# A change to a kernel

A Trainium2 kernel in raw Bass. Each change is traced through the code before it is run; then its result is given, and at the end why.

## The inputs

The reference program's inputs, by name, type and shape:

~~~text
x: float32 [2, 1024, 512]
ctx_1024: float32 [2, 2048, 512]
g_xattn: float32 [1]
g_ffn: float32 [1]
L0_xattn_cos: float32 [2048, 32]
L0_xattn_sin: float32 [2048, 32]
L0_xattn_ln_lat_g: float32 [512]
L0_xattn_ln_lat_b: float32 [512]
L0_xattn_ln_ctx_g: float32 [512]
L0_xattn_ln_ctx_b: float32 [512]
L0_xattn_Wq: float32 [512, 1024]
L0_xattn_Wkv: float32 [512, 2048]
L0_xattn_Wo: float32 [1024, 512]
L0_xattn_bo: float32 [512]
L0_ffn_rhs: float32 [512, 512]
~~~

## The kernel

This version passes the check below. Parts that the changes do not touch are left out, as marked.

~~~python
from contextlib import ExitStack
import concourse.bass as bass
from concourse import mybir
F32 = mybir.dt.float32
F32R = mybir.dt.float32r
BF16 = mybir.dt.bfloat16
ALU = mybir.AluOpType
ACT = mybir.ActivationFunctionType
AX = mybir.AxisListType
P = 128
BATCH = 2
NQ = 1024
NS = 2048
DIM = 512
HEADS = 16
DHEAD = 64
HALF = DHEAD // 2
INNER = HEADS * DHEAD
KT = DIM // P
CH = 512
CT = CH // P
QCH = BATCH * NQ // CH
CCH = BATCH * NS // CH
QUADS = HEADS // 4
PAIRS = HEADS // 2
# ... lines 26 to 31 stand in the diff
CLIP_HIGH = 59874.14171519782
INT8_MAX = 127.0
ROUND = 12582912.0
def flamingo_kernel(
    nc: bass.Bass,
    x: bass.AP,
    context: bass.AP,
    g_xattn: bass.AP,
    g_ffn: bass.AP,
    cos_t: bass.AP,
    sin_t: bass.AP,
    affines: bass.AP,
    wq: bass.AP,
    wkv: bass.AP,
    wo: bass.AP,
    bo: bass.AP,
    rhs_t: bass.AP,
    out: bass.AP,
):
# ... lines 51 to 58 stand in the diff
        ident = sb("ident", [P, P])
        ident_bf = sb("ident_bf", [P, P], BF16)
        ones = sb("ones", [P, P])
        eps_col = sb("eps_col", [P, 1])
        gates = sb("gates", [P, 2])
        gate_tanh = sb("gate_tanh", [P, 2])
        with ExitStack() as early:
# ... lines 66 to 68 left out
            tok = esb("tok", [P, KT, CH])
        k_st = [sb("k_st0", [P, 2, NS], F32R)]
        q_st = [sb("q_st0", [P, 2, NQ], F32R)]
        v_st = [sb("v_st0", [P, STEPS, P])]
        o_raw = sb("o_raw", [P, NQ])
        o_out = sb("o_out", [P, NQ])
        kqv_in = [sem(f"kqv_in{i}") for i in range(2)]
        v_stored = [sem(f"v_stored{i}") for i in range(CT)]
        def load_pair(sp, slot, b, quad, j, pair):
            for a in range(2):
                for part in range(2):
                    for half in range(2):
                        row = a * DHEAD + half * HALF
                        sp.dma_start(k_st[slot][row:row + HALF, part, :].bitcast(F32),
                                     k_scr[b, quad, 2 * part + half, bass.ds((j + a) * HALF, HALF), :]
                                     ).then_inc(kqv_in[slot], 16)
            sp.dma_start(q_st[slot][:, :, :].bitcast(F32),
                         q_scr[b, bass.ds(pair * P, P), :, :]).then_inc(kqv_in[slot], 16)
            sp.dma_start(v_st[slot][:, :, :],
                         v_scr[bass.ds(b * NS, NS), bass.ds(pair * P, P)].rearrange("(t p) d -> p t d", p=P)
                         ).then_inc(kqv_in[slot], 16)
        with ExitStack() as stage:
            projections(nc, stage, x, context, cos_t, sin_t, affines, wq, wkv, q_scr, k_scr, v_scr,
                        ident, ident_bf, ones, eps_col, g_xattn, g_ffn, gates, gate_tanh, w_stage, raw, tok, load_pair,
                        v_stored)
        with ExitStack() as scratch:
# ... lines 95 to 97 left out
            diag = ssb("diag", [P, KT, P])
            bo_row = ssb("bo_row", [P, DIM])
        late = Late(sb, sem, o_raw, o_out)
        ends = PairEnds(late, sum_scr, rec_scr, o_scr)
        with ExitStack() as stage:
            attention(nc, stage, load_pair, k_st, q_st, v_st, kqv_in, v_stored, late, ends, gate_tanh, wo, bo, rhs_t,
                      rhs_raw, rhs_int, diag, bo_row, o_scr, ident, ident_bf, ones)
        with ExitStack() as stage:
            output(nc, stage, x, o_scr, out, late, ends, gate_tanh, ident_bf, eps_col)
class Late:
    def __init__(self, sb, sem, o_raw, o_out):
        self.o_in = sb("o_in", [P, 2, OT, P])
        self.o_hi = sb("o_hi", [P, 2, OT, P], F32R)
        self.wo_hi = sb("wo_hi", [P, OT, DIM], F32R)
        self.wo_lo = sb("wo_lo", [P, OT, DIM], F32R)
        self.rhs_qt = sb("rhs_qt", [P, KT, DIM], BF16)
        self.scale_row = sb("scale_row", [P, DIM])
        self.bo_gated = sb("bo_gated", [P, DIM])
# ... lines 116 to 179 stand in the diff
    def sb(name, shape, dt=F32):
        return ctx.enter_context(nc.sbuf_tensor(name, shape, dt))
    def ps(name, shape, dt=F32):
        return ctx.enter_context(nc.psum_tensor(name, shape, dt))
    def sem(name):
        return ctx.enter_context(nc.semaphore(name))
    return sb, ps, sem
def split_product(pe, acc, stationary, moving, waits=((), (), ())):
    terms = [(s, m) for a, b in ((0, 0), (1, 0), (0, 1))
             for s, m in zip(stationary[a], moving[b], strict=True)]
    for n, (s, m) in enumerate(terms):
# ... lines 191 to 193 left out
        last = pe.matmul(acc, s, m, start=(n == 0), stop=(n == len(terms) - 1))
    return last
def projections(nc, ctx, x, context, cos_t, sin_t, affines, wq, wkv, q_scr, k_scr, v_scr,
                ident, ident_bf, ones, eps_col, g_xattn, g_ffn, gates, gate_tanh, w_stage, raw, tok, load_pair,
                v_stored):
    sb, ps, sem = tools(nc, ctx)
# ... lines 200 to 207 left out
    tok_hi = sb("tok_hi", [P, 2, KT, CH], F32R)
    tok_lo = sb("tok_lo", [P, 2, KT, CH], F32R)
    wkv_hi = sb("wkv_hi", [P, KT, 2 * INNER], F32R)
    QSLOT = 4
    with ExitStack() as latents_only:
# ... lines 213 to 215 left out
        q_hi = lsb("q_hi", [P, QSLOT, CH], F32R)
# ... lines 217 to 250 left out
    CHUNK = (slice(0, CT), moments_made, meanvar_made, std_made, rstd_made, normed)
# ... lines 252 to 281 left out
    def slot_read(eng, n):
        if isinstance(n, int) and n < 2:
            return
        if isinstance(n, int) and n < QCH + 2:
            eng.wait_ge(q_summed, MT * (n - 1))
        else:
            eng.wait_ge(k_summed, QUADS * (n - QCH - 1))
    block = ctx.enter_context(nc.Block())
    @block.sync
    def _(sp):
# ... lines 292 to 295 left out
        def load_rope(c, slot, s0):
            if not isinstance(c, int) or c >= 2:
                sp.wait_ge(k_rotated, 2 * QUADS * (c - 1))
            for f, table in enumerate((cos_t, sin_t)):
                for j in range(4):
                    sp.dma_start(rope[j * HALF:(j + 1) * HALF, slot, f, :],
                                 table[:, bass.ds(s0, CH)]).then_inc(rope_in[slot], 16)
        def load_stage(w):
# ... lines 304 to 310 left out
            if w < 2:
                for k in range(2):
                    row = (2 * w + k) * P
                    sp.dma_start(w_stage[:, s, k * INNER:(k + 1) * INNER], wq[row:row + P, :]).then_inc(stage_in[s], 16)
            else:
                row = (w - 2) * P
                for k in range(2):
                    sp.dma_start(w_stage[:, s, k * INNER:(k + 1) * INNER],
                                 wkv[row:row + P, k * INNER:(k + 1) * INNER]).then_inc(stage_in[s], 16)
# ... lines 320 to 348 left out
        def store_v(c, t, tok0):
            sp.wait_ge(v_copied, CT * c + t + 1)
            sp.dma_start(v_scr[bass.ds(tok0 + t * P, P), :], v_out[:, t, :]).then_inc(v_stored[t], 16)
        def store_k(c, quad, b, s0, part):
# ... lines 353 to 355 left out
            for half in range(2):
                sp.dma_start(k_scr[b, quad, 2 * part + half, :, bass.ds(s0, CH)],
                             t[:, s, half, :].bitcast(F32)).then_inc(k_stored[s], 16)
        def context_chunk(c, slot, ahead, order=IN_TURN):
            b, s0, tok0 = sp.snap(c // 4), sp.snap((c % 4) * CH), sp.snap(c * CH)
            for what, j in order:
# ... lines 362 to 367 left out
                before = order[order.index(("v", j)) - 1]
# ... lines 369 to 393 left out
    def _(pool):
        pool.memset(ident[:, :], 0.0).then_inc(consts_set, 1)
        pool.memset(ident_bf[:, :], 0.0).then_inc(consts_set, 1)
        pool.memset(ones[:, :], 1.0).then_inc(consts_set, 1)
# ... lines 398 to 414 left out
    def _(act):
        def split_weight(w):
# ... lines 417 to 419 left out
            act.activation(dst, w_stage[:, s, :], ACT.Copy).then_inc(w_hi_made, 1)
        def sqrt(p, part=CHUNK):
# ... lines 422 to 424 left out
        def affine(n):
# ... lines 426 to 428 left out
            for k in range(KT):
                act.wait_ge(turned, KT * n + k + 1)
                act.activation(tok[:, k, :], turn_ps[:, k, :], ACT.Identity, bias=gains[:, which + 1, k:k + 1],
                               scale=gains[:, which, k:k + 1]).then_inc(affine_made, 1)
        act.dma_start(gates[:, 0:1], g_xattn.broadcast_to((P, 1))).then_inc(gates_in, 16)
        act.dma_start(gates[:, 1:2], g_ffn.broadcast_to((P, 1))).then_inc(gates_in, 16)
# ... lines 435 to 446 left out
        for n in range(QCH):
            for m in range(MT):
# ... lines 449 to 452 left out
                act.activation(q_hi[:, g % QSLOT, :], proj_ps[:, g % 4, :], ACT.Copy).then_inc(q_hi_made, 1)
# ... lines 454 to 463 left out
        def context_chunk(c, slot, ahead, order=IN_TURN):
            if ahead:
                sqrt(last_pass(c + QCH + 1))
            for what, j in order:
                if what == "k":
# ... lines 469 to 475 left out
                    act.activation(k_raw[:, j % 2, :, :], banks(what, j, order), ACT.Copy).then_inc(k_copied, 1)
# ... lines 477 to 480 left out
                act.activation(v_out[:, j, :], banks(what, j, order), ACT.Copy).then_inc(v_copied, 1)
# ... lines 482 to 490 left out
    def _(dve):
        def measure(n, slot, p, again, part=CHUNK):
# ... lines 493 to 499 left out
            for t in range(CT)[tiles]:
                last = dve.bn_stats(moments[:, t, :], raw[:, slot, t, :])
            last.then_inc(moments_made, 1)
            dve.wait_ge(moments_made, p + 1)
            dve.memset(spacer[:, :], 0.0)
            for t in range(CT)[tiles]:
                last = dve.bn_aggr(meanvar[:, t, :], moments[:, t, :])
            last.then_inc(meanvar_made, 1)
        def chunk_turn(n):
            return n // 2 + 1
        def normalise(slot, p, part=CHUNK):
            tiles, _, _, std_made, rstd_made, normed = part
            dve.wait_ge(std_made, p + 1)
            dve.reciprocal(rstd[:, tiles], std[:, tiles]).then_inc(rstd_made, 1)
            dve.wait_ge(rstd_made, p + 1)
            for t in range(CT)[tiles]:
                last = dve.tensor_scalar(raw[:, slot, t, :], raw[:, slot, t, :], meanvar[:, t, 0:1],
                                         rstd[:, t:t + 1], ALU.subtract, ALU.mult)
            last.then_inc(normed, 1)
        def tok_split(n, slot):
            slot_read(dve, n)
            for half in range(2):
                rows = slice(half * KT // 2, (half + 1) * KT // 2)
                dve.wait_ge(affine_made, KT * n + rows.stop)
                last = dve.tensor_copy(tok_hi[:, slot, rows, :], tok[:, rows, :])
            last.then_inc(tok_hi_made, 1)
# ... lines 526 to 554 left out
        def context_chunk(c, slot, ahead):
# ... lines 556 to 559 left out
            for j in range(QUADS):
# ... lines 561 to 563 left out
                for f, made in ((0, k_cos), (1, k_sin)):
                    last = dve.tensor_tensor(made[:, :, :], k_raw[:, s, :, :],
                                             rope[:, slot, f:f + 1, :].broadcast_to((P, 2, CH)), ALU.mult)
                last.then_inc(k_turning, 1)
# ... lines 568 to 571 left out
                dve.tensor_tensor(k_rot[:, s, 1, :], k_cos[:, 1, :], k_sin[:, 0, :], ALU.add).then_inc(k_rotated, 1)
# ... lines 573 to 589 left out
    def _(pe):
        def turn(n, slot):
# ... lines 592 to 598 left out
            for k in range(KT):
                if not isinstance(n, int) or n >= 1:
                    pe.wait_ge(affine_made, KT * (n - 1) + k + 1)
                for t in range(FRONT_TILES if parted else 0, CT):
                    last = pe.transpose(turn_ps[:, k, t * P:(t + 1) * P], raw[:, slot, t, k * P:(k + 1) * P],
                                        ident[:, :])
                last.then_inc(turned, 1)
# ... lines 606 to 608 left out
        for n in range(QCH):
            slot = n % 2
            for m in range(MT):
# ... lines 612 to 614 left out
                last = split_product(
# ... lines 616 to 619 left out
                last.then_inc(q_summed, 1)
                if m == (4 if n == 0 else 3):
                    turn(n + 1, 1 - slot)
        pe.wait_ge(w_hi_made, 6)
        pe.wait_ge(wkv_lo_made, 4)
        def context_chunk(c, slot, ahead, order=IN_TURN):
            for what, j in order:
                if what == "k":
                    if order is K_AHEAD and j == 3:
                        pe.wait_ge(affine_made, KT * (QCH + CCH))
                    elif not (isinstance(c, int) and c == 0 and j == 0):
                        pe.wait_ge(k_copied, QUADS * c + j)
                    for half in range(2):
                        if isinstance(c, int) and c == 0 and j == 0:
                            pe.wait_ge(q_lo_made, QCH * MT - 1 + half)
                        cols = (2 * j + half) * P
                        last = split_product(
                            pe, banks(what, j, order)[:, half, :],
                            [[w[:, k, cols:cols + P] for k in range(KT)] for w in (wkv_hi, wkv_lo)],
                            [[t[:, slot, k, :] for k in range(KT)] for t in (tok_hi, tok_lo)],
                            [[(tok_hi_made, c + QCH + 1)], [], [(tok_lo_made, c + QCH + 1)]])
                    last.then_inc(k_summed, 1)
                    continue
                if not (isinstance(c, int) and c == 0 and j == 0) and not (order is K_AHEAD and j == 3):
                    pe.wait_ge(v_copied, CT * c + j)
                for half in range(2):
                    cols = INNER + half * CH
                    last = split_product(
                        pe, banks(what, j, order)[:, half, :],
                        [[t[:, slot, k, j * P:(j + 1) * P] for k in range(KT)] for t in (tok_hi, tok_lo)],
                        [[w[:, k, cols:cols + CH] for k in range(KT)] for w in (wkv_hi, wkv_lo)])
                last.then_inc(v_summed, 1)
                if j == 1 and ahead:
                    turn(c + QCH + 1, 1 - slot)
        context_chunk(0, 0, True)
        with pe.Fori(0, CCH // 2 - 1) as i:
            for slot in (1, 0):
                context_chunk(2 * i + 2 - slot, slot, True)
        context_chunk(CCH - 1, 1, False, K_AHEAD)
# ... lines 659 to 678 stand in the diff
    clipped = sem("clipped")
    added = sem("added")
    valued = sem("valued")
    summed = sem("summed")
    bo_in = sem("bo_in")
# ... lines 684 to 688 left out
    diag_made = sem("diag_made")
    rhs_turned = sem("rhs_turned")
    rhs_copied = sem("rhs_copied")
    row_made = sem("row_made")
    row_copied = sem("row_copied")
# ... lines 694 to 700 stand in the diff
        body(0, 0)
        body(1, 1)
        with eng.Fori(1, ALLPAIRS // 2 - 1) as i:
            for slot in range(2):
                body(2 * i + slot, slot)
        body(ALLPAIRS - 2, 0)
        body(ALLPAIRS - 1, 1)
    block = ctx.enter_context(nc.Block())
    @block.sync
    def _(sp):
# ... lines 711 to 718 stand in the diff
        sp.dma_start(rhs_raw[:, :, :], rhs_t.rearrange("(t p) k -> p t k", p=P)).then_inc(rhs_in, 16)
        for w in range(WO_PIECES):
            if w == 1:
                load(1, 1, 0, 1)
            if w:
                sp.wait_ge(wo_lo_made, w)
# ... lines 725 to 858 stand in the diff
            if k in (3, 5, 7, 9):
                t = (k - 3) // 2
                if t == 0:
                    dve.wait_ge(rhs_in, 16)
                dve.tensor_reduce(rhs_amax[:, t:t + 1], rhs_raw[:, t, :], AX.X, ALU.max,
                                  apply_absolute_value=True).then_inc(rhs_step, 1)
            if k == 11:
                dve.wait_ge(rhs_step, KT)
                dve.tensor_scalar(rhs_scale[:, :], rhs_amax[:, :], 1e-12, 1.0 / INT8_MAX, ALU.max,
                                  ALU.mult).then_inc(rhs_step, 1)
                dve.wait_ge(rhs_step, KT + 1)
                dve.reciprocal(rhs_inv[:, :], rhs_scale[:, :]).then_inc(rhs_step, 1)
            if k in range(12, 12 + 3 * KT):
                op, t = divmod(k - 12, KT)
                row = rhs_raw[:, t, :]
                dve.wait_ge(rhs_step, KT + 2 if op == 0 else KT + 3 + (op - 1) * KT + t)
                if op == 0:
                    made = dve.tensor_scalar(row, row, rhs_inv[:, t:t + 1], ROUND, ALU.mult, ALU.add)
                elif op == 1:
                    made = dve.tensor_scalar(row, row, ROUND + INT8_MAX, ROUND - INT8_MAX, ALU.min, ALU.max)
# ... lines 879 to 910 stand in the diff
        pool.wait_ge(bo_in, 16)
        pool.tensor_scalar(late.bo_gated[:, :], bo_row[:, :], gate_tanh[:, 0:1], None, ALU.mult)
        for w in range(WO_PIECES):
            rows = slice(2 * w, 2 * w + 2)
            pool.wait_ge(wo_hi_made, w + 1)
            pool.tensor_tensor(late.wo_lo[:, rows, :], wo_raw[:, :, :], late.wo_hi[:, rows, :].bitcast(F32),
                               ALU.subtract).then_inc(wo_lo_made, 1)
def output(nc, ctx, x, o_scr, out, late, ends, gate_tanh, ident_bf, eps_col):
    sb, ps, sem = tools(nc, ctx)
    TILES = BATCH * NQ // P
    TPB = NQ // P
    DEPTH = 5
    PEELED = TPB
    LAST = ALLPAIRS - 1
# ... lines 925 to 965 left out
    def first(t, k=1):
        return isinstance(t, int) and t < k
    def is_last(t):
        return isinstance(t, int) and t == TILES - 1
    def there(t):
        return not isinstance(t, int) or 0 <= t < TILES
    def all_turns(eng, turn):
        for t in range(PEELED):
            turn(t, [(t - k) % 2 for k in range(DEPTH + 1)])
        with eng.Fori(PEELED // 2, TILES // 2) as i:
            for j in range(2):
                turn(2 * i + j, [(j - k) % 2 for k in range(DEPTH + 1)])
        for t in range(TILES, TILES + DEPTH):
            turn(t, [(t - k) % 2 for k in range(DEPTH + 1)])
    def mid_slot(eng, t):
        return t % 4 if isinstance(t, int) else eng.snap(t % 4)
    block = ctx.enter_context(nc.Block())
    @block.sync
    def _(sp):
        def load_x(t, s, row):
            if not first(t, 2):
                sp.wait_ge(biased, t - 1)
            sp.dma_start(x_in[:, s, :], x[bass.ds(row, P), :]).then_inc(x_loaded[s], 16)
        def turn(t, slots):
            b, col, row = sp.snap(t // TPB), sp.snap((t % TPB) * P), sp.snap((t - 1) * P)
            s = slots[0]
            if there(t) and not first(t, 2):
                sp.wait_ge(o_lo_made, t - 1)
                sp.dma_start(late.o_in[:, s, :, :],
                             o_scr[b, :, bass.ds(col, P)].rearrange("(k p) n -> p k n", p=P)
# ... lines 996 to 1007 stand in the diff
    @block.tensor
    def _(pe):
        def turn(t, slots):
            terms = []
            if there(t - 1):
                s = slots[1]
                pe.wait_ge(late.o_hi_made, t)
                if not first(t - 1, 2):
# ... lines 1016 to 1018 left out
            def attend(part):
                for n in part:
                    last = pe.matmul(wo_ps[:, slots[1], :], *terms[n], start=(n == 0), stop=(n == 3 * OT - 1))
                return last
            if terms:
                attend(range(0, 2 * OT))
            if there(t - 3):
                s = slots[3]
                pe.wait_ge(int_made, t - 2)
                if not first(t - 3, 2):
                    pe.wait_ge(qt_copied, t - 4)
                for k in range(KT):
                    last = pe.transpose(turn_ps[:, s, k, :], y_int[:, s, k * P:(k + 1) * P], ident_bf[:, :])
                last.then_inc(int_turned, 1)
# ... lines 1033 to 1035 left out
            if there(t - 3):
                pe.wait_ge(qt_copied, t - 2)
                if not first(t - 3, 2):
                    pe.wait_ge(z_made, t - 4)
                for k in range(KT):
                    last = pe.matmul(ffn_ps[:, s, :], y_qt[:, s, k, :], late.rhs_qt[:, k, :],
                                     start=(k == 0), stop=(k == KT - 1))
                last.then_inc(multiplied, 1)
        all_turns(pe, turn)
    @block.scalar
    def _(act):
        def turn(t, slots):
            if there(t) and not first(t):
# ... lines 1049 to 1052 left out
                act.activation(late.o_hi[:, s, :, :], late.o_in[:, s, :, :], ACT.Copy).then_inc(late.o_hi_made, 1)
# ... lines 1054 to 1057 left out
            if there(t - 3):
# ... lines 1059 to 1062 left out
                act.activation(y_qt[:, s, :, :], turn_ps[:, s, 0:KT, :], ACT.Copy).then_inc(qt_copied, 1)
            if there(t - 5):
                s = slots[5]
                row = act.snap((t - 5) * P)
# ... lines 1067 to 1072 left out
    def _(dve):
        def measure(t, slots):
# ... lines 1075 to 1079 left out
            dve.scalar_tensor_tensor(out=x_mid[:, s4, :], in0=wo_ps[:, s, :], scalar=gate_tanh[:, 0:1],
                                     in1=x_bias[:, s, :], op0=ALU.mult, op1=ALU.add).then_inc(mid_made, 1)
# ... lines 1082 to 1087 left out
        def finish(t, slots):
            s, s4 = slots[4], mid_slot(dve, t - 4)
            dve.wait_ge(multiplied, t - 3)
            if not first(t - 4, 2):
                dve.wait_ge(res_made, t - 5)
            dve.scalar_tensor_tensor(out=z[:, s, :], in0=ffn_ps[:, s, :], scalar=lgate[:, s4, :],
                                     in1=late.scale_row[:, :], op0=ALU.mult, op1=ALU.mult).then_inc(z_made, 1)
        def quantise(t, slots):
# ... lines 1096 to 1098 left out
            dve.reciprocal(rstd[:, :], std[:, s, :]).then_inc(chain, 1)
# ... lines 1100 to 1108 left out
            dve.reciprocal(linv[:, :], lscale[:, :]).then_inc(chain, 1)
            dve.wait_ge(chain, base + 6)
            dve.tensor_scalar(y_round[:, :], y[:, :], linv[:, 0:1], ROUND, ALU.mult, ALU.add).then_inc(chain, 1)
# ... lines 1112 to 1114 left out
            dve.wait_ge(chain, base + 8)
            if not first(t - 2, 2):
                dve.wait_ge(int_turned, t - 3)
            dve.tensor_scalar(y_int[:, s, :], y_clip[:, :], ROUND, None, ALU.subtract).then_inc(int_made, 1)
        def turn(t, slots):
# ... lines 1120 to 1126 stand in the diff
            if there(t - 2):
                quantise(t, slots)
            if ending:
                finish(t, slots)
        all_turns(dve, turn)
    @block.gpsimd
    def _(pool):
        def turn(t, slots):
# ... lines 1135 to 1139 left out
            if there(t - 1):
                s = slots[1]
                pool.wait_ge(x_loaded[s], 16 * ((t - 1) // 2 + 1))
                if not first(t - 1, 2):
                    pool.wait_ge(mid_made, t - 2)
                pool.tensor_tensor(x_bias[:, s, :], x_in[:, s, :], late.bo_gated[:, :], ALU.add).then_inc(biased, 1)
            if there(t - 4):
                s, s4 = slots[4], mid_slot(pool, t - 4)
                pool.wait_ge(z_made, t - 3)
                if not first(t - 4, 2) and not is_last(t - 4):
                    pool.wait_ge(res_stored[s], 16 * ((t - 4) // 2))
                pool.tensor_tensor(last_res[:, :] if is_last(t - 4) else res[:, s, :], z[:, s, :], x_mid[:, s4, :],
                                   ALU.add).then_inc(res_made, 1)
            if isinstance(t, int) and t == 5:
                for half in range(2):
                    ends.normalise(pool, LAST, half)
        all_turns(pool, turn)
# ... lines 1157 to 1188 left out
~~~

## The check

Each version is built for the chip and then run in the instruction-level simulator with its race detector on. The run must end, and the outputs must be finite and agree with the reference within bounds. A version can fail by a data race, a semaphore race, a deadlock, NaN or inf, wrong values, a read of memory that it has not written, or a refusal by the build. The simulator fills memory that was never written with NaN and refuses most reads of bytes that still belong to an earlier tile. The race detector takes semaphore waits and drains, with what follows from them, as order. Queue order serves between TensorE's matmuls and transposes, except in the row-tile case below; on another engine it does not order a compute instruction's write after an earlier compute instruction's read, whatever the distance. It also counts as data races, when nothing orders them, two engines on one PSUM bank and 32-partition quadrant, reads included; two matmuls from different row tiles of one tiling mode into one bank and quadrant; and two Pool instructions in which different Q7 cores both read or both write the same 16 partitions, the cores being counted from each operand's start partition. A wait on an engine's compute instruction covers its earlier compute instructions. Most reads of SBUF or PSUM bytes last written under another tensor's name are refused, padding included.

## Change 1, to the kernel above

~~~diff
--- before.py
+++ after.py
@@ -26,6 +26,7 @@
 ALLPAIRS = BATCH * PAIRS
 STEPS = NS // P
 OT = INNER // P
+SUM_ROWS = P // 4
 EPS = 1e-5
 SCALE = DHEAD**-0.5
 CLIP_LOW = 1.670170079024566e-05
@@ -51,8 +52,8 @@
     q_scr = nc.dram_tensor("q_scr", (BATCH, INNER, 2, NQ), F32, kind="Internal").ap()
     k_scr = nc.dram_tensor("k_scr", (BATCH, QUADS, 4, P, NS), F32, kind="Internal").ap()
     v_scr = nc.dram_tensor("v_scr", (BATCH * NS, INNER), F32, kind="Internal").ap()
-    sum_scr = nc.dram_tensor("sum_scr", (ALLPAIRS, 2, NQ), F32, kind="Internal").ap()
-    rec_scr = nc.dram_tensor("rec_scr", (ALLPAIRS, 2, NQ), F32, kind="Internal").ap()
+    sum_scr = nc.dram_tensor("sum_scr", (ALLPAIRS, 2, 4, CH), F32, kind="Internal").ap()
+    rec_scr = nc.dram_tensor("rec_scr", (ALLPAIRS, 2, 2, CH), F32, kind="Internal").ap()
     o_scr = nc.dram_tensor("o_scr", (BATCH, INNER, NQ), F32, kind="Internal").ap()
     with ExitStack() as ctx:
         sb, _, sem = tools(nc, ctx)
@@ -116,64 +117,68 @@
         self.o_raw = o_raw
         self.o_out = o_out
         self.recip = sb("recip", [P, NQ])
-        self.sum_row = sb("sum_row", [P, NQ])
-        self.sum_sq = sb("sum_sq", [P, 2, NQ // P])
-        self.rec_sq = sb("rec_sq", [P, 2, NQ // P])
+        self.sum_row = sb("sum_row", [P, CH])
+        self.sum_sq = sb("sum_sq", [P, 2, 4, CH // P])
+        self.sum_both = sb("sum_both", [P, 2, 2, CH // P])
+        self.rec_sq = sb("rec_sq", [P, 2, 2, CH // P])
         self.o_loaded = [sem(f"o_loaded{i}") for i in range(2)]
         self.o_hi_made = sem("o_hi_made3")
         self.sum_copied = sem("sum_copied")
         self.sum_stored = sem("sum_stored")
         self.sum_in = sem("sum_in")
+        self.sum_joined = sem("sum_joined")
         self.rec_made = sem("rec_made")
         self.rec_stored = sem("rec_stored")
         self.rec_in = sem("rec_in")
         self.o_copied = sem("o_copied")
         self.o_made = sem("o_made")
-        self.o_stored = sem("o_stored")
+        self.o_stored = [sem(f"o_stored{i}") for i in range(2)]
 class PairEnds:
     def __init__(self, late, sum_scr, rec_scr, o_scr):
         self.late, self.sum_scr, self.rec_scr, self.o_scr = late, sum_scr, rec_scr, o_scr
-    def store_sums(self, sp, n):
+    def store_sums(self, sp, n, half):
         late = self.late
-        sp.wait_ge(late.sum_copied, n + 1)
-        sp.dma_start(self.sum_scr[n], late.sum_row[0:P:DHEAD, :]).then_inc(late.sum_stored, 16)
-    def load_sums(self, sp, n):
+        sp.wait_ge(late.sum_copied, 2 * n + half + 1)
+        sp.dma_start(self.sum_scr[n, half], late.sum_row[0:P:SUM_ROWS, :]).then_inc(late.sum_stored, 16)
+    def load_sums(self, sp, n, half):
         late = self.late
-        sp.wait_ge(late.sum_stored, 16 * (n + 1))
-        sp.dma_start(late.sum_sq[:, :, :], self.sum_scr[n].rearrange("a (p j) -> p a j", p=P)
+        sp.wait_ge(late.sum_stored, 16 * (2 * n + half + 1))
+        sp.dma_start(late.sum_sq[:, half, :, :], self.sum_scr[n, half].rearrange("g (p j) -> p g j", p=P)
                      ).then_inc(late.sum_in, 16)
-    def store_reciprocals(self, sp, n):
+    def store_reciprocals(self, sp, n, half):
         late = self.late
-        sp.wait_ge(late.rec_made, n + 1)
-        sp.dma_start(self.rec_scr[n].rearrange("a (p j) -> p a j", p=P), late.rec_sq[:, :, :]
+        sp.wait_ge(late.rec_made, 2 * n + half + 1)
+        sp.dma_start(self.rec_scr[n, half].rearrange("a (p j) -> p a j", p=P), late.rec_sq[:, half, :, :]
                      ).then_inc(late.rec_stored, 16)
-    def load_reciprocals(self, sp, n):
+    def load_reciprocals(self, sp, n, half):
         late = self.late
-        sp.wait_ge(late.rec_stored, 16 * (n + 1))
+        sp.wait_ge(late.rec_stored, 16 * (2 * n + half + 1))
         for a in range(2):
-            sp.dma_start(late.recip[a * DHEAD:(a + 1) * DHEAD, :],
-                         self.rec_scr[n, a:a + 1, :].broadcast_to((DHEAD, NQ))).then_inc(late.rec_in, 16)
-    def fetch_reciprocals(self, sp, n):
-        for step in (self.store_sums, self.load_sums, self.store_reciprocals, self.load_reciprocals):
-            step(sp, n)
-    def store_output(self, sp, n, b, pair):
+            sp.dma_start(late.recip[a * DHEAD:(a + 1) * DHEAD, half * CH:(half + 1) * CH],
+                         self.rec_scr[n, half, a:a + 1, :].broadcast_to((DHEAD, CH))).then_inc(late.rec_in, 16)
+    def store_output(self, sp, n, half, b, pair):
         late = self.late
-        sp.wait_ge(late.o_made, 2 * (n + 1))
-        sp.dma_start(self.o_scr[b, bass.ds(pair * P, P), :], late.o_out[:, :]).then_inc(late.o_stored, 16)
-    def reciprocals(self, dve, n):
+        cols = slice(half * CH, (half + 1) * CH)
+        sp.wait_ge(late.o_made, 2 * n + half + 1)
+        sp.dma_start(self.o_scr[b, bass.ds(pair * P, P), cols], late.o_out[:, cols]
+                     ).then_inc(late.o_stored[half], 16)
+    def reciprocals(self, dve, n, half):
         late = self.late
-        dve.wait_ge(late.sum_in, 16 * (n + 1))
+        turn = 2 * n + half
+        dve.wait_ge(late.sum_in, 16 * (turn + 1))
+        dve.tensor_tensor(late.sum_both[:, half, :, :], late.sum_sq[:, half, 0:2, :], late.sum_sq[:, half, 2:4, :],
+                          ALU.add).then_inc(late.sum_joined, 1)
+        dve.wait_ge(late.sum_joined, turn + 1)
         if not isinstance(n, int) or n >= 1:
-            dve.wait_ge(late.rec_stored, 16 * n)
-        dve.reciprocal(late.rec_sq[:, :, :], late.sum_sq[:, :, :]).then_inc(late.rec_made, 1)
+            dve.wait_ge(late.rec_stored, 16 * (turn - 1))
+        dve.reciprocal(late.rec_sq[:, half, :, :], late.sum_both[:, half, :, :]).then_inc(late.rec_made, 1)
     def normalise(self, eng, n, half):
         late = self.late
-        cols = slice(half * NQ // 2, (half + 1) * NQ // 2)
-        if half == 0:
-            eng.wait_ge(late.rec_in, 32 * (n + 1))
-            eng.wait_ge(late.o_copied, n + 1)
-            if not isinstance(n, int) or n >= 1:
-                eng.wait_ge(late.o_stored, 16 * n)
+        cols = slice(half * CH, (half + 1) * CH)
+        eng.wait_ge(late.rec_in, 32 * (2 * n + half + 1))
+        eng.wait_ge(late.o_copied, 2 * n + half + 1)
+        if not isinstance(n, int) or n >= 1:
+            eng.wait_ge(late.o_stored[half], 16 * n)
         eng.tensor_tensor(late.o_out[:, cols], late.o_raw[:, cols], late.recip[:, cols], ALU.mult
                           ).then_inc(late.o_made, 1)
 def tools(nc, ctx):
@@ -659,20 +664,25 @@
 def attention(nc, ctx, load_pair, k_st, q_st, v_st, kqv_in, v_stored, late, ends, gate_tanh, wo, bo, rhs_t,
               rhs_raw, rhs_int, diag, bo_row, o_scr, ident, ident_bf, ones):
     sb, ps, sem = tools(nc, ctx)
-    PSLOT = 4
+    BATCH_UNITS = 4
+    UNITS = 2 * STEPS
+    BATCHES = UNITS // BATCH_UNITS
+    HALF_BATCHES = BATCHES // 2
+    BANKS = 3
+    ADDS = 2 * HALF_BATCHES - 1
     k_st.append(sb("k_st1", [P, 2, NS], F32R))
     q_st.append(sb("q_st1", [P, 2, NQ], F32R))
     v_st.append(sb("v_st1", [P, STEPS, P]))
-    prob = sb("prob", [P, PSLOT, 2, NQ])
-    prob_sum = sb("prob_sum", [P, 2, 2, NQ])
+    prob = sb("prob", [P, 2, BATCH_UNITS, 2 * CH])
+    prob_sum = sb("prob_sum", [P, 2, 2, 2, CH])
     wo_raw = sb("wo_raw", [P, 2, DIM])
     rhs_amax = sb("rhs_amax", [P, KT])
     rhs_scale = sb("rhs_scale", [P, KT])
     rhs_inv = sb("rhs_inv", [P, KT])
-    score_ps = ps("score_ps", [P, 2, 2, NQ // 2])
-    value_ps = ps("value_ps", [P, NQ])
-    sum_ps = ps("sum_ps", [P, NQ])
-    rhs_ps = sum_ps[:, :].bitcast(BF16).rearrange("p (k t c) -> p k t c", k=KT, t=KT)
+    score_ps = ps("score_ps", [P, BANKS, 2, CH])
+    value_ps = ps("value_ps", [P, CH])
+    sum_ps = ps("sum_ps", [P, CH])
+    rhs_ps = sum_ps[:, :].bitcast(BF16).rearrange("p (k t c) -> p k t c", k=KT // 2, t=KT)
     row_ps = sum_ps[:, 0:DIM]
     scored = sem("scored")
     exped = sem("exped")
@@ -694,7 +704,7 @@
     KQV = 16 * 10
     TERMS = ((0, 0), (1, 0), (0, 1))
     WO_PIECES = OT // 2
-    WO_STEPS = (3, 9, 11, 13)
+    WO_BATCHES = (1, 3, 4, 5)
     def first(n, k=1):
         return isinstance(n, int) and n < k
     def all_pairs(eng, body):
@@ -711,8 +721,22 @@
         def load(n, slot, b, pair):
             quad, j = sp.snap(pair // 2), sp.snap((pair % 2) * 2)
             if not first(n, 2):
-                sp.wait_ge(valued, STEPS * (n - 1))
+                sp.wait_ge(valued, BATCHES * (n - 1))
             load_pair(sp, slot, b, quad, j, pair)
+        def after(n, where, before, loading=None):
+            ends.store_sums(sp, n, 0)
+            ends.load_sums(sp, n, 0)
+            if before is not None:
+                ends.store_output(sp, n - 1, 1, *before)
+            ends.store_reciprocals(sp, n, 0)
+            ends.load_reciprocals(sp, n, 0)
+            if loading is not None:
+                load(n + 2, *loading)
+            ends.store_sums(sp, n, 1)
+            ends.load_sums(sp, n, 1)
+            ends.store_output(sp, n, 0, *where)
+            ends.store_reciprocals(sp, n, 1)
+            ends.load_reciprocals(sp, n, 1)
         for s in range(CT):
             sp.wait_ge(v_stored[s], 16 * CCH)
         sp.dma_start(bo_row[:, :], bo.broadcast_to((P, DIM))).then_inc(bo_in, 16)
@@ -725,134 +749,150 @@
             sp.dma_start(wo_raw[:, :, :],
                          wo[2 * w * P:(2 * w + 2) * P, :].rearrange("(t p) n -> p t n", p=P)).then_inc(wo_in, 16)
         for n in range(2):
-            load(n + 2, n, 0, n + 2)
-            ends.fetch_reciprocals(sp, n)
-            ends.store_output(sp, n, 0, n)
+            after(n, (0, n), (0, n - 1) if n else None, (n, 0, n + 2))
         with sp.Fori(1, ALLPAIRS // 2 - 1) as i:
             for slot in range(2):
                 n = 2 * i + slot
-                load(n + 2, slot, sp.snap((n + 2) // PAIRS), sp.snap((n + 2) % PAIRS))
-                ends.fetch_reciprocals(sp, n)
-                ends.store_output(sp, n, sp.snap(n // PAIRS), sp.snap(n % PAIRS))
-        sp.wait_ge(late.o_stored, 16 * (ALLPAIRS - 2))
+                here, last, ahead = [(sp.snap((n + d) // PAIRS), sp.snap((n + d) % PAIRS)) for d in (0, -1, 2)]
+                after(n, here, last, (slot,) + ahead)
+        n = ALLPAIRS - 2
+        after(n, (BATCH - 1, PAIRS - 2), (BATCH - 1, PAIRS - 3))
+        for half in range(2):
+            sp.wait_ge(late.o_stored[half], 16 * PAIRS)
         for t in range(2):
             sp.dma_start(late.o_in[:, t, :, :],
                          o_scr[0, :, t * P:(t + 1) * P].rearrange("(k p) n -> p k n", p=P)).then_inc(late.o_loaded[t], 16)
-        ends.fetch_reciprocals(sp, ALLPAIRS - 2)
-        ends.store_output(sp, ALLPAIRS - 2, BATCH - 1, PAIRS - 2)
+        ends.store_sums(sp, n + 1, 0)
+        ends.load_sums(sp, n + 1, 0)
+        ends.store_output(sp, n, 1, BATCH - 1, PAIRS - 2)
     @block.tensor
     def _(pe):
-        def scores(n, slot, s):
-            if s == 0:
+        def scores(n, slot, b):
+            if b == 0:
                 pe.wait_ge(kqv_in[slot], KQV * (n // 2 + 1))
-            for half in range(2):
-                g = 2 * (STEPS * n + s) + half
-                if not (first(n) and s == 0):
-                    pe.wait_ge(exped, g - 1)
-                cols = slice(half * 512, (half + 1) * 512)
+            for u in range(b * BATCH_UNITS, (b + 1) * BATCH_UNITS):
+                half, s = divmod(u, STEPS)
+                cols = slice(half * CH, (half + 1) * CH)
+                if u >= BANKS:
+                    pe.wait_ge(exped, UNITS * n + u - BANKS + 1)
+                elif not first(n):
+                    pe.wait_ge(exped, UNITS * n - (UNITS - 1 - u) % BANKS)
                 for t, (k_part, q_part) in enumerate(TERMS):
                     for a in range(2):
                         rows = slice(a * DHEAD, (a + 1) * DHEAD)
-                        last = pe.matmul(score_ps[:, half, a, :], k_st[slot][rows, k_part, s * P:(s + 1) * P],
+                        last = pe.matmul(score_ps[:, u % BANKS, a, :], k_st[slot][rows, k_part, s * P:(s + 1) * P],
                                          q_st[slot][rows, q_part, cols], start=(t == 0), stop=(t == len(TERMS) - 1))
                 last.then_inc(scored, 1)
-        def values(n, slot, s):
-            g = STEPS * n + s
-            pe.wait_ge(clipped, g + 1)
-            if s == 0 and not first(n):
-                pe.wait_ge(late.o_copied, n)
-            for half in range(2):
-                cols = slice(half * 512, (half + 1) * 512)
+        def values(n, slot, b):
+            pe.wait_ge(clipped, BATCHES * n + b + 1)
+            if b % HALF_BATCHES == 0 and not (first(n) and b == 0):
+                pe.wait_ge(late.o_copied, 2 * n + b // HALF_BATCHES)
+            for i in range(BATCH_UNITS):
+                s = (b * BATCH_UNITS + i) % STEPS
                 for a in range(2):
                     rows = slice(a * DHEAD, (a + 1) * DHEAD)
-                    last = pe.matmul(value_ps[rows, cols], v_st[slot][:, s, rows], prob[:, s % PSLOT, a, cols],
+                    last = pe.matmul(value_ps[rows, :], v_st[slot][:, s, rows], prob[:, b % 2, i, a * CH:(a + 1) * CH],
                                      start=(s == 0), stop=(s == STEPS - 1))
             last.then_inc(valued, 1)
-        def sums(n, slot):
-            pe.wait_ge(added, (STEPS - 1) * (n + 1))
-            if not first(n):
-                pe.wait_ge(late.sum_copied, n)
+        def sums(n, half):
+            pe.wait_ge(added, ADDS * (2 * n + half + 1))
+            if not (first(n) and half == 0):
+                pe.wait_ge(late.sum_copied, 2 * n + half)
+            if first(n, 2) and not first(n) and half == 0:
                 pe.wait_ge(row_copied, 1)
-            for half in range(2):
-                cols = slice(half * 512, (half + 1) * 512)
+            for j in range(2):
                 for a in range(2):
-                    last = pe.matmul(sum_ps[a * DHEAD:(a + 1) * DHEAD, cols], ones[:, 0:DHEAD],
-                                     prob_sum[:, slot, a, cols], start=True, stop=True)
+                    row = (2 * j + a) * SUM_ROWS
+                    last = pe.matmul(sum_ps[row:row + SUM_ROWS, :], ones[:, 0:SUM_ROWS], prob_sum[:, half, j, a, :],
+                                     start=True, stop=True)
             last.then_inc(summed, 1)
+        def turn_rhs(part):
+            pe.wait_ge(late.sum_copied, 2)
+            if part == 0:
+                pe.wait_ge(rhs_step, KT + 2 + 3 * KT)
+            else:
+                pe.wait_ge(rhs_copied, 1)
+            for k in range(KT // 2):
+                for t in range(KT):
+                    rows = slice((part * KT // 2 + k) * P, (part * KT // 2 + k + 1) * P)
+                    last = pe.transpose(rhs_ps[:, k, t, :], rhs_int[:, t, rows], ident_bf[:, :])
+            last.then_inc(rhs_turned, 1)
+        def spread_scales():
+            pe.wait_ge(diag_made, KT)
+            pe.wait_ge(rhs_copied, 2)
+            for t in range(KT):
+                last = pe.matmul(row_ps[:, t * P:(t + 1) * P], ones[:, :], diag[:, t, :], start=True, stop=True)
+            last.then_inc(row_made, 1)
         def pair(n, slot):
-            scores(n, slot, 0)
-            if not first(n):
-                values(n - 1, 1 - slot, STEPS - 1)
-            for s in range(1, STEPS):
-                scores(n, slot, s)
-                values(n, slot, s - 1)
-                if s == 2 and not first(n):
-                    sums(n - 1, 1 - slot)
-                if isinstance(n, int) and n == 1 and s == 9:
-                    pe.wait_ge(rhs_step, KT + 2 + 3 * KT)
-                    pe.wait_ge(late.sum_copied, 1)
-                    for k in range(KT):
-                        for t in range(KT):
-                            last = pe.transpose(rhs_ps[:, k, t, :], rhs_int[:, t, k * P:(k + 1) * P], ident_bf[:, :])
-                    last.then_inc(rhs_turned, 1)
-                if isinstance(n, int) and n == 1 and s == 12:
-                    pe.wait_ge(diag_made, KT)
-                    pe.wait_ge(rhs_copied, 1)
-                    for t in range(KT):
-                        last = pe.matmul(row_ps[:, t * P:(t + 1) * P], ones[:, :], diag[:, t, :], start=True, stop=True)
-                    last.then_inc(row_made, 1)
+            for b in range(BATCHES):
+                scores(n, slot, b)
+                if b >= 1:
+                    values(n, slot, b - 1)
+                elif not first(n):
+                    values(n - 1, 1 - slot, BATCHES - 1)
+                if b == 1 and not first(n):
+                    sums(n - 1, 1)
+                if b == HALF_BATCHES + 1:
+                    sums(n, 0)
+                if isinstance(n, int) and n == 1 and b in (2, 3):
+                    turn_rhs(b - 2)
+                if isinstance(n, int) and n == 1 and b == 4:
+                    spread_scales()
         all_pairs(pe, pair)
-        values(ALLPAIRS - 1, 1, STEPS - 1)
+        values(ALLPAIRS - 1, 1, BATCHES - 1)
         sums(ALLPAIRS - 1, 1)
     @block.scalar
     def _(act):
-        def exps(n, s):
-            for half in range(2):
-                g = STEPS * n + s
-                cols = slice(half * 512, (half + 1) * 512)
-                act.wait_ge(scored, 2 * g + half + 1)
-                if not (first(n) and s < PSLOT):
-                    act.wait_ge(valued, g - PSLOT + 1)
-                    behind = max(s - PSLOT, 1) if s >= PSLOT else s - PSLOT + 1
-                    act.wait_ge(added, (STEPS - 1) * n + behind)
-                act.activation(prob[:, s % PSLOT, :, cols], score_ps[:, half, :, :], ACT.Exp, scale=SCALE).then_inc(exped, 1)
-        def copy_values(n):
-            act.wait_ge(valued, STEPS * (n + 1))
+        def exps(n, b):
+            for u in range(b * BATCH_UNITS, (b + 1) * BATCH_UNITS):
+                act.wait_ge(scored, UNITS * n + u + 1)
+                if u % BATCH_UNITS == 0 and not (first(n) and b < 2):
+                    act.wait_ge(valued, BATCHES * n + b - 1)
+                    act.wait_ge(added, ADDS * (2 * n + (b - 2) // HALF_BATCHES) + 2 * ((b - 2) % HALF_BATCHES) + 1)
+                act.activation(prob[:, b % 2, u % BATCH_UNITS, :], score_ps[:, u % BANKS, :, :], ACT.Exp, scale=SCALE
+                               ).then_inc(exped, 1)
+        def copy_values(n, half):
+            act.wait_ge(valued, BATCHES * n + HALF_BATCHES * (half + 1))
             if not first(n):
-                act.wait_ge(late.o_made, 2 * n)
-            act.activation(late.o_raw[:, :], value_ps[:, :], ACT.Copy).then_inc(late.o_copied, 1)
-        def copy_sums(n):
-            act.wait_ge(summed, n + 1)
-            if not first(n):
-                act.wait_ge(late.sum_stored, 16 * n)
+                act.wait_ge(late.o_made, 2 * n + half - 1)
+            act.activation(late.o_raw[:, half * CH:(half + 1) * CH], value_ps[:, :], ACT.Copy).then_inc(late.o_copied, 1)
+        def copy_sums(n, half):
+            act.wait_ge(summed, 2 * n + half + 1)
+            if not (first(n) and half == 0):
+                act.wait_ge(late.sum_stored, 16 * (2 * n + half))
             act.activation(late.sum_row[:, :], sum_ps[:, :], ACT.Copy).then_inc(late.sum_copied, 1)
+        def copy_rhs(part):
+            act.wait_ge(rhs_turned, part + 1)
+            act.activation(late.rhs_qt[:, part * KT // 2:(part + 1) * KT // 2, :], rhs_ps, ACT.Copy).then_inc(rhs_copied, 1)
         def pair(n, slot):
-            exps(n, 0)
-            if not first(n):
-                copy_values(n - 1)
-            for s in range(1, STEPS):
-                exps(n, s)
-                if s == 3 and not first(n):
-                    copy_sums(n - 1)
-                if isinstance(n, int) and n == 0 and s in WO_STEPS:
-                    w = WO_STEPS.index(s)
+            for b in range(BATCHES):
+                if b == 1 and not first(n):
+                    copy_values(n - 1, 1)
+                if b == HALF_BATCHES + 1:
+                    copy_values(n, 0)
+                if b == 2 and not first(n):
+                    copy_sums(n - 1, 1)
+                if b == HALF_BATCHES + 2:
+                    copy_sums(n, 0)
+                if isinstance(n, int) and n == 1 and b in (3, 4):
+                    copy_rhs(b - 3)
+                if isinstance(n, int) and n == 1 and b == 5:
+                    act.wait_ge(row_made, 1)
+                    act.activation(late.scale_row[:, :], row_ps, ACT.Copy).then_inc(row_copied, 1)
+                exps(n, b)
+                if isinstance(n, int) and n == 0 and b in WO_BATCHES:
+                    w = WO_BATCHES.index(b)
                     act.wait_ge(wo_in, 16 * (w + 1))
                     act.activation(late.wo_hi[:, 2 * w:2 * w + 2, :], wo_raw[:, :, :], ACT.Copy).then_inc(wo_hi_made, 1)
-                if isinstance(n, int) and n == 0 and s == 14:
+                if isinstance(n, int) and n == 0 and b == 7:
                     act.wait_ge(rhs_step, KT + 1)
                     for t in range(KT):
                         act.activation(diag[:, t, :], ident[:, :], ACT.Copy, scale=rhs_scale[:, t:t + 1]).then_inc(diag_made, 1)
-                if isinstance(n, int) and n == 1 and s == 11:
-                    act.wait_ge(rhs_turned, 1)
-                    act.activation(late.rhs_qt[:, :, :], rhs_ps, ACT.Copy).then_inc(rhs_copied, 1)
-                if isinstance(n, int) and n == 1 and s == 14:
-                    act.wait_ge(row_made, 1)
-                    act.activation(late.scale_row[:, :], row_ps, ACT.Copy).then_inc(row_copied, 1)
         all_pairs(act, pair)
         act.wait_ge(late.o_loaded[0], 16)
         act.activation(late.o_hi[:, 0, :, :], late.o_in[:, 0, :, :], ACT.Copy).then_inc(late.o_hi_made, 1)
-        copy_values(ALLPAIRS - 1)
-        copy_sums(ALLPAIRS - 1)
+        copy_values(ALLPAIRS - 1, 1)
+        copy_sums(ALLPAIRS - 1, 1)
     @block.vector
     def _(dve):
         def quantise_rhs(k):
@@ -879,32 +919,39 @@
                 else:
                     made = dve.tensor_scalar(rhs_int[:, t, :], row, ROUND, None, ALU.subtract)
                 made.then_inc(rhs_step, 1)
-        def add_probs(n, slot, s):
-            dve.wait_ge(clipped, STEPS * n + s + 1)
-            total = prob_sum[:, slot, :, :]
-            if s == 1:
-                if not first(n, 2):
-                    dve.wait_ge(summed, n - 1)
-                dve.tensor_tensor(total, prob[:, 0, :, :], prob[:, 1, :, :], ALU.add).then_inc(added, 1)
-            else:
-                dve.wait_ge(added, (STEPS - 1) * n + s - 1)
-                dve.tensor_tensor(total, total, prob[:, s % PSLOT, :, :], ALU.add).then_inc(added, 1)
+        def clip(n, b):
+            tile = prob[:, b % 2, :, :]
+            dve.wait_ge(exped, UNITS * n + (b + 1) * BATCH_UNITS)
+            dve.tensor_scalar(tile, tile, CLIP_LOW, CLIP_HIGH, ALU.max, ALU.min).then_inc(clipped, 1)
+        def add_probs(n, b):
+            half, part = divmod(b, HALF_BATCHES)
+            total = prob_sum[:, half, :, :, :].rearrange("p j a c -> p j (a c)")
+            halves = [prob[:, b % 2, j:j + 2, :] for j in (0, 2)]
+            before = ADDS * (2 * n + half) + 2 * part - 1
+            dve.wait_ge(clipped, BATCHES * n + b + 1)
+            if part == 0:
+                if not first(n):
+                    dve.wait_ge(summed, 2 * (n - 1) + half + 1)
+                dve.tensor_tensor(total, halves[0], halves[1], ALU.add).then_inc(added, 1)
+                return
+            for j in range(2):
+                dve.wait_ge(added, before + j)
+                dve.tensor_tensor(total, total, halves[j], ALU.add).then_inc(added, 1)
         def pair(n, slot):
-            for s in range(STEPS):
-                tile = prob[:, s % PSLOT, :, :]
-                dve.wait_ge(exped, 2 * (STEPS * n + s) + 2)
-                dve.tensor_scalar(tile, tile, CLIP_LOW, CLIP_HIGH, ALU.max, ALU.min).then_inc(clipped, 1)
-                behind = 0 if isinstance(n, int) and n == ALLPAIRS - 1 else 1
-                if s == 0 and not first(n):
-                    add_probs(n - 1, 1 - slot, STEPS - 1)
-                if s >= 1 + behind:
-                    add_probs(n, slot, s - behind)
-                if s == 6 and not first(n):
-                    ends.reciprocals(dve, n - 1)
-                if s in (10, 13) and not first(n):
-                    ends.normalise(dve, n - 1, s // 13)
-                if first(n, 2):
-                    quantise_rhs(STEPS * n + s)
+            for b in range(BATCHES):
+                clip(n, b)
+                add_probs(n, b)
+                if b == 7 and not (isinstance(n, int) and n == ALLPAIRS - 1):
+                    ends.reciprocals(dve, n, 0)
+                if b == 1 and not first(n):
+                    ends.normalise(dve, n - 1, 0)
+                if b == 3 and not first(n):
+                    ends.reciprocals(dve, n - 1, 1)
+                if b == 5 and not first(n):
+                    ends.normalise(dve, n - 1, 1)
+                if first(n):
+                    for k in range(3):
+                        quantise_rhs(3 * b + k)
         all_pairs(dve, pair)
     @block.gpsimd
     def _(pool):
@@ -996,12 +1043,18 @@
                              ).then_inc(late.o_loaded[s], 16)
             if there(t - 1):
                 load_x(t - 1, slots[1], row)
-            if isinstance(t, int) and t in (1, 2, 4, 5):
-                {1: ends.store_sums, 2: ends.load_sums, 4: ends.store_reciprocals,
-                 5: ends.load_reciprocals}[t](sp, LAST)
+            if isinstance(t, int) and t == 1:
+                ends.store_sums(sp, LAST, 1)
+            if isinstance(t, int) and t == 2:
+                ends.load_sums(sp, LAST, 1)
+            if isinstance(t, int) and t in (4, 5):
+                for half in range(2):
+                    (ends.store_reciprocals if t == 4 else ends.load_reciprocals)(sp, LAST, half)
             if isinstance(t, int) and t == TPB - 1:
-                ends.store_output(sp, LAST, BATCH - 1, PAIRS - 1)
-                sp.wait_ge(late.o_stored, 16 * ALLPAIRS)
+                for half in range(2):
+                    ends.store_output(sp, LAST, half, BATCH - 1, PAIRS - 1)
+                for half in range(2):
+                    sp.wait_ge(late.o_stored[half], 16 * ALLPAIRS)
         all_turns(sp, turn)
         for s in range(2):
             sp.wait_ge(res_stored[s], 16 * TILES // 2)
@@ -1120,7 +1173,8 @@
             if there(t - 2):
                 measure(t, slots)
             if isinstance(t, int) and t == 3:
-                ends.reciprocals(dve, LAST)
+                for half in range(2):
+                    ends.reciprocals(dve, LAST, half)
             ending = isinstance(t, int) and t == TILES + 1
             if there(t - 4) and not ending:
                 finish(t, slots)
~~~

### Trace

1. Hunks, in order.
 - Constants: `SUM_ROWS = 32`.
 - Scratch: `sum_scr` is (16, 2, 4, 512) and `rec_scr` is (16, 2, 2, 512).
 - `Late`/`PairEnds`: `sum_row` narrows, `sum_both` and `sum_joined` are new, every step takes a `half`, and `o_stored` becomes two semaphores.
 - Attention buffers: `prob` [P,2,4,1024], `prob_sum` [P,2,2,2,512], `score_ps` with 3 slots, `value_ps` and `sum_ps` with 512 columns each.
 - SP: `after` replaces `fetch_reciprocals`, and the tail changes.
 - PE, ACT and DVE: loops run over 8 batches of 4 units.
 - Output: SP turns 1, 2, 4, 5 and 7, and DVE turn 3.

2. Space. `score_ps` holds 3*2*512 fp32, which is 6 banks. `value_ps` and `sum_ps` take one each, so 8 of 8. In SBUF, `prob` stays at 32 KiB and `prob_sum` at 16 KiB, while `sum_row` loses 2 KiB. The sum shrinks.

3. Score slots. For u >= 3, `exped >= 32n + u - 2` means that unit u-3 is done. Across pairs, u=0 waits for 32n-1 (unit 30, slot 0), u=1 for 32n (unit 31, slot 1), and u=2 for 32n-2 (unit 29, slot 2). All are exact. The two row tiles (a=0, 1) write different banks, so the row-tile rule is kept.

4. `prob` reuse. `exps(n,b)` waits `valued >= 8n+b-1`, covering batch b-2. With ADDS=7, b=2 waits added 14n+1, b=5 waits 14n+7, and b=0 gives 7*(2n-1)+5, batch 6 of the pair before. Each matches the last add of batch b-2. In `add_probs`, part 1 waits 7h+1 and then 7h+2, which orders the read-modify-write on DVE. Part 0 waits `summed >= 2(n-1)+half+1`, the last reader of that `prob_sum` half.

5. Sums. Four matmuls with K=128 write rows 0, 32, 64 and 96 of one bank. These are column tiles in separate quadrants, so each `start=True` clears only its own. Row g=2j+a, and the join adds g 0:2 to g 2:4, giving one row per a. `sum_row[0:P:32]` steps partitions in dim 0. Values are right.

6. Can the engines deadlock in a pair?
 - ACT at b=5 waits `valued >= 8n+4`, from `values(n,3)`, issued in PE's b=4 before `scores(n,5)`. PE `values(n,4)` waits `o_copied >= 2n+1` afterwards. No cycle.
 - For n=1, `turn_rhs(0)` at b=2 needs `sum_copied` 2, from ACT b=2. `copy_rhs(0)` is at ACT b=3, `turn_rhs(1)` at PE b=3, `copy_rhs(1)` at ACT b=4, `spread_scales` at PE b=4, the row copy at ACT b=5, and `sums(1,0)` at PE b=5. `rhs_step` 18 is reached by k=23, and pair 0 runs k=0..23.
 - The rhs view holds 2*4*128 bf16, exactly one bank.

7. SP in `after(n)`. `store_sums(n,0)` needs ACT b=6. `store_output(n-1,1)` needs DVE b=5, whose reciprocals were loaded at the end of `after(n-1)`. `load(n+2)` waits `valued >= 8(n+1)`, met in PE's next b=0, which needs only inputs already requested. It advances.

8. Are counting semaphores shared by DMAs in flight in the steady state? `rec_in` gets 32 per half, and `normalise(n,0)` waits `32 * (2n+1)`. SP issues `load_reciprocals(n,1)` only after `store_output(n,0)` has waited `o_made >= 2n+1`, which follows that wait. `load_reciprocals(n+1,0)` likewise follows `store_output(n,1)`. For `sum_in`, `load_sums(n,1)` comes after `store_reciprocals(n,0)` waited `rec_made >= 2n+1`, so half 0's load was consumed. `rec_stored` and `sum_stored` are waited by SP itself before the next store. Each intermediate count has one possible set of increments.

9. Reuse of the other tiles.
 - `recip` half h is overwritten after SP has seen `o_made` for that half of the earlier pair.
 - `o_raw` is covered by `o_made >= 2n+half-1`.
 - `rec_sq` is covered by `rec_stored >= 16*(turn-1)`.
 - `sum_both` is covered through SP's earlier `rec_made` wait, then `sum_in`.
 - `o_out` is covered by `o_stored[half] >= 16n`.

10. Does the same protection hold for LAST = 15? DVE skips `reciprocals(15,0)` at b=7: `if b == 7 and not (... n == ALLPAIRS - 1)`. SP nevertheless runs `ends.load_sums(sp, n + 1, 0)` at attention's tail, adding 16 toward `sum_in` = 496. It then waits only on `o_made` in `store_output(n, 1, ...)`. In output, t=1 does `store_sums(LAST, 1)` and t=2 `load_sums(LAST, 1)`, a second `sum_in` DMA. The first wait on the former load is DVE at t=3, `sum_in >= 16*31 = 496`. No printed SP wait between the two covers the first load, and a block end is not shown to await a DMA. So, going by the printed waits on `sum_in` alone, it is in doubt whether 496 might be composed of increments from both loads.

11. Output SP turn 4 issues `store_reciprocals(15,0)` and `(15,1)` back to back. Their waits are `rec_made` 31 and 32, and nothing waits `rec_stored` between them. At turn 5 `load_reciprocals(15,0)` waits `rec_stored >= 16*31 = 496`, with the second store already issued, whose full total is 512. The Trainium skill's DMA page states that 16 engines finish independently, and that two DMAs in flight on one semaphore can fill each other's count. The 496 can be met partly by half 1's store, and queue order does not give completion order.

12. Then `load_reciprocals(15,1)` issues right behind `(15,0)`, all on `rec_in`. Pool at t=5 runs `normalise(pool, LAST, 0)`, waiting `rec_in >= 32*31 = 992` while up to 1024 is in flight. `store_output(15,0)`, which separated the halves in the steady state, comes only at t=7. The old code waited on the full total for both row groups, so it had no intermediate count. This is another instance, independent of any block boundary.

13. Could steps 11 and 12 be closed elsewhere? DVE's `reciprocals(15,1)` waits `rec_stored >= 16*30`, before turn 4's stores; it orders nothing there. Pool waits `o_copied` and `o_stored[half]`, unrelated to `rec_in`. No line closes them.

14. Weighing. The attention loops, banks, slots and arithmetic close. The fault lies in the last pair, where both halves' DMAs overlap on `rec_stored`, on `rec_in` and possibly on `sum_in`, while waits ask for the first half's count. The structure exists on every schedule. It should be reported as a wait that different increments can meet. The resulting unordered access to `rec_scr` or `recip` makes a data-race report the next candidate. The forecast is a semaphore race.

Verdict before the run: it fails with a semaphore race (chance of passing: 8 in 100).

### Result

The version failed with a semaphore race.

~~~text
SemaphoreRace: SP (I-7406) waits for semaphore $159 rec_stored >= 496, which can be met by SP (I-7398) (incremented it to 496) and also by SP (I-7400) (incremented it to 512): on hardware the wait may pass after either.
~~~

## Trying a fix

Steps 11 and 12 found it. SP's `rec_stored >= 496` is load_reciprocals(15,0); I-7398 and I-7400 are both halves' stores. A repair must finish half 0's DMAs before half 1 increments `rec_stored`, `rec_in` or `sum_in`; SP, the issuer of all, is the one place.

~~~diff
--- before.py
+++ after.py
@@ -1047,8 +1047,11 @@
                 ends.store_sums(sp, LAST, 1)
             if isinstance(t, int) and t == 2:
+                sp.wait_ge(late.sum_in, 16 * (2 * LAST + 1))
                 ends.load_sums(sp, LAST, 1)
             if isinstance(t, int) and t in (4, 5):
-                for half in range(2):
-                    (ends.store_reciprocals if t == 4 else ends.load_reciprocals)(sp, LAST, half)
+                if t == 5:
+                    sp.wait_ge(late.rec_in, 32 * (2 * LAST + 1))
+                ends.store_reciprocals(sp, LAST, t - 4)
+                ends.load_reciprocals(sp, LAST, t - 4)
             if isinstance(t, int) and t == TPB - 1:
                 for half in range(2):
~~~

`rec_stored` now reaches 496 before the second store is issued, `rec_in` 992 before the second pair of loads, and `sum_in` 496 before `load_sums(LAST, 1)`, so later increments are ordered after the counted ones. All three awaited counts come from DMAs already issued, and no space is added. Pool's turn 5 still receives 1024 from SP's turn 5, so a deadlock is unlikely. A fault elsewhere that the first message hid remains the main risk. Chance of passing: 82 in 100.

The patched version passed the check.

The run confirms that the patched lines pass the check; the patched version was not run on a chip. It cures the fault and gives up the overlap of the halves' reciprocal DMAs in the last pair. The `sum_in` wait was not tested alone. "A repair must finish half 0's DMAs" and "SP ... is the one place" are too strong: one semaphore per half, as in `o_stored[half]`, would serve too.

## Why change 1 failed

The deciding rule comes from the message and also from the Trainium skill's DMA page: a wait for only the first one's count, on a semaphore fed by two DMAs in flight, can pass before the first has landed. Before the change each pair had one store of reciprocals, and SP waited for its full total.

A chip could be harmed. The page reports stale bytes with a shared semaphore, and here the load could read old bytes of `rec_scr` (not run).

The trace in hindsight. Step 11 decided it, with the message's own 496 and 512.

Step 12's `rec_in` fault follows from the code: half 0 waits for 992 while up to 1024 is in flight. The first run did not report it, and the patched version removes it with SP's wait for 992 before half 1's loads.

Step 10's `sum_in` doubt rested on block-end behaviour that is not shown. The message did not name that semaphore, so the result does not confirm the doubt. SP's wait for 496 before `load_sums(LAST, 1)` removes the doubt too.

To carry over. When a step is split into halves that count on one semaphore, check the peeled tail separately from the loop: for each wait on the first half's total, confirm that the second half's increments are ordered after that wait or after the increments that it counts.
